# A change to a kernel

A Trainium2 kernel in raw Bass for eight cores. Each change is traced through the code before it is run; then its result is given, and at the end why.

## The inputs

The reference program's inputs, by name, type and shape, before any split over the cores:

~~~text
x: float32 [16, 512, 512]
ctx_1024: float32 [16, 512, 512]
g_xattn: float32 [1]
g_ffn: float32 [1]
L0_ffn_w1: float32 [2048, 512]
L0_ffn_b1: float32 [2048]
L0_ffn_w2: float32 [512, 2048]
L0_ffn_b2: float32 [512]
~~~

## The kernel

This version passes the check below. Parts that the changes do not touch are left out, as marked.

~~~python
from contextlib import ExitStack
import numpy as np
import concourse.bass as bass
from concourse import mybir
ALU = mybir.AluOpType
ACT = mybir.ActivationFunctionType
F32 = mybir.dt.float32
BF16 = mybir.dt.bfloat16
F16 = mybir.dt.float16
F8 = mybir.dt.float8e4
CORES = 8
P = 128
HEADS = 16
LOCAL = 128
NEG = -1e9
EPS = 1e-5
BLK = 4
DC = 4
GRP = 4
GROUPS = HEADS // GRP
PAIRS = HEADS // 2
HALF = 2
BIG = 3.0e38
ROWS = 3 * (512 // HEADS)
QUERIES = 3
K_DIRECT, Q_DIRECT = 2, 1
PROBS = 2
PE_SUMS = 12
W1_STAGES = 4
W2_PIECES = 16
EXP_LAG = 2
NMAX_LAG = GRP
NMAXT_LAG = GRP + 2
ROWS_LAG = GRP + 2
ST_LAG = 8
EXPT_LAG = ST_LAG + 1
SELECT_LAG = EXPT_LAG + GRP - 1
PV_LAG = ST_LAG + 6
ONES_LAG = PV_LAG + 1
PICK_AT = HEADS - GRP + ONES_LAG + 2
SPARE = 3 * P
LAST_PV = HEADS - GRP + PV_LAG
OUT_COPY_AT = LAST_PV + 1
OUT_AT = LAST_PV + 3
ATTN_AT = OUT_AT
X1_AT = ATTN_AT + 1
STATS2_AT = X1_AT + 1
NORM2_AT = STATS2_AT + 2
XT_AT = NORM2_AT + 1
QT_AT = -20
STATS1_AT, NORM1_AT, Q_HI_AT, Q_LO_AT = QT_AT - 8, QT_AT - 5, QT_AT - 4, QT_AT - 2
KT_AT = -24
K_HI_AT, K_LO_AT = KT_AT - 6, KT_AT - 5
FFN_AT = HEADS * (HALF - 1) + XT_AT + 2
FFN1_RATE, FFN2_RATE = 8, 4
WARM_UP = {K_HI_AT: 7, QT_AT + 1: 3}
FILLED = range(40)
W1_AT, W1_STEP = 8, 4
W2_AT, W2_STEP = FFN_AT - 4, 2
BULK_AT = 16
def window(qb):
    lo, hi = max(0, qb - 1), min(BLK - 1, qb + 1)
    return lo, hi - lo + 1, (lo - qb + 1) * P
def key_due(t, at, blocks):
    return [n for n in range(blocks) if t == at + (2 if n == 1 else HEADS * n)]
def query_due(t, at, blocks):
    return [n for n in range(blocks) if t == at + HEADS * n + (7 if n == 1 else 0)]
def head(t, lag, blocks):
    s = t - lag
    return [(s // HEADS, s % HEADS, s)] if 0 <= s < HEADS * blocks else []
def unit(t, lag, blocks):
    return [(n, h // GRP, s // GRP) for n, h, s in head(t, lag, blocks) if h % GRP == 0]
def flamingo_block(nc, x, ctx_in, g_xattn, g_ffn, w1t, b1t, w2t, b2, picks, out):
    NB, N, D = x.shape
    FT = w1t.shape[0]
    F = FT * P
    DH = D // HEADS
    SCALE = float(DH) ** -0.5
    BLOCKS = NB * BLK
    HALVES = BLOCKS // HALF
    FFN1_SLOTS = FT * 3 * DC // FFN1_RATE
    FFN2_SLOTS = FT // FFN2_RATE
    FFN_SLOTS = FFN1_SLOTS + HALF * FFN2_SLOTS
    assert N == BLK * P and D == DC * P and F == FT * P and FFN_SLOTS == HALF * HEADS
    def due(t, at):
        return [n for n in range(BLOCKS) if t == HEADS * n + at]
    def ffn1_done_at(s, f):
        return FFN_AT + FFN_SLOTS * s + (3 * DC * (f + 1) - 1) // FFN1_RATE
    def ffn2_done_at(n):
        return FFN_AT + FFN_SLOTS * (n // HALF) + FFN1_SLOTS + FFN2_SLOTS * (n % HALF + 1) - 1
    def sums_on_pe(u):
        return u < PE_SUMS
    def ones_due(t):
        return [u for n, g, u in unit(t, ONES_LAG, BLOCKS) if sums_on_pe(u)]
    def picks_due(t):
        return [n for n in range(BLOCKS) if t == HEADS * n + PICK_AT and sums_on_pe(GROUPS * n)]
    T_TILES = [t for t in range(FFN_AT + FFN_SLOTS * HALVES) if head(t, ST_LAG, BLOCKS) or ones_due(t)]
    S_TILES = [t for t in range(FFN_AT + FFN_SLOTS * HALVES) if head(t, 0, BLOCKS) or picks_due(t)]
    CLOCK = range(K_HI_AT, FFN_AT + FFN_SLOTS * HALVES + 4)
    with ExitStack() as stack:
        def sb(name, shape, dt):
            return stack.enter_context(nc.sbuf_tensor(name, shape, dt))
        def bank(name):
            return stack.enter_context(nc.psum_tensor(name, [P, 512], F32))
        def sem(name):
            return stack.enter_context(nc.semaphore(name))
        ctx_sb = [sb(f"ctx_sb{b}", [P, BLK, D], F32) for b in range(NB)]
        x1 = [sb(f"x1_{b}", [P, BLK, D], F32) for b in range(NB)]
        norm1 = sb("norm1", [P, D], F32)
        norm2 = sb("norm2", [P, 2, D], F32)
        q_split = sb("q_split", [P, 2, HEADS, 2, DH], F16)
        k_split = sb("k_split", [P, 2, HEADS, 2, DH], F16)
        queries = sb("queries", [P, QUERIES, HEADS, P], F16)
        keys = sb("keys", [P, BLK, HEADS, P], F16)
        packed_k = sb("packed_k", [P, PAIRS, P], F16)
        packed_q = sb("packed_q", [P, PAIRS, P], F16)
# ... lines 117 to 131 left out
        ident = sb("ident", [P, P], F32)
# ... lines 133 to 141 left out
        stats1 = sb("stats1", [P, BLOCKS, 6], F32)
        aggr1 = sb("aggr1", [P, BLOCKS, 2], F32)
        veps1 = sb("veps1", [P, BLOCKS], F32)
        rstd1 = sb("rstd1", [P, BLOCKS], F32)
# ... lines 146 to 149 left out
        mhalf = sb("mhalf", [P, 1], F32)
        s_bank = [bank(f"s_bank{i}") for i in range(2)]
        t_bank = [bank(f"t_bank{i}") for i in range(2)]
        f_bank = [bank(f"f_bank{i}") for i in range(2)]
        o_bank = bank("o_bank")
        m_bank = bank("m_bank")
# ... lines 156 to 159 left out
        x_landed = [sem(f"x_landed{n}") for n in range(BLOCKS)]
        ctx_landed = [sem(f"ctx_landed{n}") for n in range(BLOCKS)]
# ... lines 162 to 165 left out
        stats1_done, aggr1_done, veps1_done = sem("stats1_done"), sem("aggr1_done"), sem("veps1_done")
        rstd1_done, norm1_done = sem("rstd1_done"), sem("norm1_done")
        q_hi_done, q_lo_done = sem("q_hi_done"), sem("q_lo_done")
        k_hi_done, k_lo_done = sem("k_hi_done"), sem("k_lo_done")
        qT_done, q_even, q_odd = sem("qT_done"), sem("q_even"), sem("q_odd")
        kT_done, k_even, k_odd = sem("kT_done"), sem("k_even"), sem("k_odd")
        q_packed, k_packed = sem("q_packed"), sem("k_packed")
        q_rows = [sem(f"q_rows{i}") for i in range(QUERIES)]
        k_rows = [sem(f"k_rows{i}") for i in range(BLK)]
        scores_done, max_done, exp_done = sem("scores_done"), sem("max_done"), sem("exp_done")
# ... lines 176 to 185 left out
        x_rows = x.rearrange("b (t p) d -> (b t) p d", p=P)
        out_rows = out.rearrange("b (t p) d -> (b t) p d", p=P)
        ctx_rows = ctx_in.rearrange("b (t p) d -> (b t) p d", p=P)
        def x1_of(n):
            return x1[n // BLK][:, n % BLK, :]
        def ctx_of(n):
            return ctx_sb[n // BLK][:, n % BLK, :]
        def by_head(rows):
            return rows.rearrange("p (h d) -> p h d", h=HEADS)
        def place(h):
            return h % 2 * PAIRS + h // 2
        def group_of(block, g):
            return block.rearrange("p (o e) t -> p o e t", o=2)[:, :, g * GRP // 2:(g + 1) * GRP // 2, :]
        def nmax_broadcast():
            rows = m_bank[ROWS:P, :].bitcast(F16)[:, 0:P]
            return rows.unsqueeze(1).unsqueeze(1).broadcast_to([P - ROWS, 2, GRP // 2, P])
        def k_rows_of(n):
            return 16 * sum(1 if i < K_DIRECT else 4 for i in range(n % BLK, n + 1, BLK))
        def q_rows_of(n):
            return 16 * sum(1 if i < Q_DIRECT else 4 for i in range(n % QUERIES, n + 1, QUERIES))
        def xt_of(xt, n):
            return xt[:, :, n // HALF % 2, n % HALF, :]
# ... lines 208 to 212 left out
        def last_select(u):
            return sum(1 for v, _, _ in selects if v <= u)
        def width_of(u):
            return window(u // GROUPS % BLK)[1]
        def w1_tile(f):
            return slice(None), slice(None), slice(f * P, (f + 1) * P)
        def w1_stage(f):
            i = f % W1_STAGES
            quarter = FT // 4
            buffer = (hq[:, (i + 1) * quarter:(i + 2) * quarter].rearrange("p f s t -> p (f s t)") if i < 3
                      else y16[:].rearrange("p t d -> p (t d)"))
            return buffer.bitcast(F32).rearrange("p (c o) -> p c o", c=DC)
        def w2_stage(k):
            return y[:, k % 2, :]
# ... lines 227 to 232 left out
            jobs += [(t, 2, "qT", n) for n in query_due(t, QT_AT, BLOCKS)]
        jobs += [(GRP * u + NMAXT_LAG, 3, "nmaxT", u) for u in range(BLOCKS * GROUPS)]
        jobs.sort()
        def split_bank(kind, n):
            return {("kT", 0): o_bank, ("kT", 1): f_bank[0], ("qT", 0): m_bank}.get((kind, n), m_bank)[:].bitcast(F16)
        block = stack.enter_context(nc.Block())
        @block.sync
        def _(sp):
            sp.dma_start(ctx_of(0), ctx_rows[0]).then_inc(ctx_landed[0], 16)
            sp.dma_start(x1_of(0), x_rows[0]).then_inc(x_landed[0], 16)
            for n in range(1, BLK):
                sp.dma_start(ctx_of(n), ctx_rows[n]).then_inc(ctx_landed[n], 16)
                sp.dma_start(x1_of(n), x_rows[n]).then_inc(x_landed[n], 16)
                if n == 1:
                    for kb in range(2):
                        sp.dma_start(keys[ROWS:P, kb, :, :], picks).then_inc(picks_landed[kb], 16)
                elif n == 2:
                    for kb in range(2, BLK):
                        sp.dma_start(keys[ROWS:P, kb, :, :], picks).then_inc(picks_landed[kb], 16)
            for i, gate in enumerate((g_xattn, g_ffn)):
                sp.dma_start(gates[:, i:i + 1], gate.rearrange("(a n) -> a n", a=1).broadcast_to([P, 1])).then_inc(small_in, 16)
            sp.dma_start(b1_sb[:], b1t).then_inc(small_in, 16)
            sp.dma_start(norm2[:, 1, :], b2.rearrange("(a n) -> a n", a=1).broadcast_to([P, D])).then_inc(small_in, 16)
            for t in CLOCK:
                for n in key_due(t, KT_AT + 2, BLOCKS):
                    if n >= K_DIRECT:
                        sp.wait_ge(k_packed, n - K_DIRECT + 1)
                        if n >= BLK:
                            sp.wait_ge(st_done, HEADS * (n - 2))
                        for odd in range(2):
                            to = keys[:, n % BLK, odd * PAIRS:(odd + 1) * PAIRS, :]
                            for rows, hi in ((slice(0, 2 * DH), 0), (slice(2 * DH, 3 * DH), DH)):
                                at = 2 * DH * odd + hi
                                sp.dma_start(to[rows], packed_k[at:at + rows.stop - rows.start]).then_inc(k_rows[n % BLK], 16)
                for n in query_due(t, QT_AT + 2, BLOCKS):
                    if n >= Q_DIRECT:
                        sp.wait_ge(q_packed, n - Q_DIRECT + 1)
                        if n >= QUERIES:
                            sp.wait_ge(st_done, HEADS * (n - QUERIES + 1))
                        for odd in range(2):
                            to = queries[:, n % QUERIES, odd * PAIRS:(odd + 1) * PAIRS, :]
                            for rows in (slice(0, 2 * DH), slice(2 * DH, 3 * DH)):
                                at = 2 * DH * odd
                                sp.dma_start(to[rows], packed_q[at:at + rows.stop - rows.start]).then_inc(q_rows[n % QUERIES], 16)
                for n in range(BLK, BLOCKS):
                    if t == BULK_AT + n - BLK:
                        sp.dma_start(x1_of(n), x_rows[n]).then_inc(x_landed[n], 16)
                        sp.dma_start(ctx_of(n), ctx_rows[n]).then_inc(ctx_landed[n], 16)
                for f in range(FT):
                    if t == W1_AT + W1_STEP * (f - W1_STAGES) + 2:
                        if f >= W1_STAGES:
                            sp.wait_ge(w1_lo_done, 2 * (f - W1_STAGES + 1))
                        sp.dma_start(w1_stage(f), w1t[f]).then_inc(w1_landed[f % W1_STAGES], 16)
                for k in range(W2_PIECES):
                    if t == W2_AT + W2_STEP * (k - 2) + 1:
                        if k >= 2:
                            sp.wait_ge(w2_done, k - 1)
                        sp.dma_start(w2_stage(k), w2t[k]).then_inc(w2_landed[k % 2], 16)
                for n in range(BLOCKS):
                    if t == ffn2_done_at(n) + 2:
                        sp.wait_ge(y_done, n + 1)
                        sp.dma_start(out_rows[n], y[:, n % HALF, :]).then_inc(stored[n % HALF], 16)
            for q in stored:
                sp.wait_ge(q, 16 * HALVES)
        @block.gpsimd
        def _(pool):
            nc.gpsimd.memset(ident[:], 0.0).then_inc(consts_ready, 1)
            nc.gpsimd.memset(ident16[:], 0.0).then_inc(consts_ready, 1)
            nc.gpsimd.memset(mask[:], 0.0).then_inc(consts_ready, 1)
            nc.gpsimd.memset(mhalf[:], -0.5).then_inc(consts_ready, 1)
            pool.wait_ge(consts_ready, 4)
            for eye in (ident, ident16):
                nc.gpsimd.affine_select(out=eye[:], in_=eye[:], compare_op=ALU.not_equal, fill=1.0, base=0,
                                        pattern=[[-1, P]], channel_multiplier=1).then_inc(consts_ready, 1)
            nc.gpsimd.affine_select(out=mask[:], in_=mask[:], compare_op=ALU.is_ge, fill=NEG / SCALE, base=0,
                                    pattern=[[1, 3 * P]], channel_multiplier=-1).then_inc(consts_ready, 1)
            pool.wait_ge(consts_ready, 7)
            nc.gpsimd.affine_select(out=mask[:], in_=mask[:], compare_op=ALU.is_ge, fill=NEG / SCALE, base=2 * LOCAL,
                                    pattern=[[-1, 3 * P]], channel_multiplier=1).then_inc(consts_ready, 1)
            nc.gpsimd.memset(ones[:], 1.0).then_inc(ones_ready, 1)
            nc.gpsimd.memset(nmax[:], 0.0).then_inc(nmax_ready, 1)
            for t in CLOCK:
                for n in key_due(t, K_LO_AT, BLOCKS):
                    pool.wait_ge(k_hi_done, n + 1)
                    nc.gpsimd.tensor_tensor(k_split[:, n % 2, :, 0, :], by_head(ctx_of(n)), k_split[:, n % 2, :, 1, :],
                                            ALU.subtract).then_inc(k_lo_done, 1)
                for n in due(t, STATS2_AT):
                    pool.wait_ge(veps2_done, n + 1)
                    nc.gpsimd.tensor_tensor(rstd2[:, n:n + 1], veps2[:, n:n + 1], mhalf[:], ALU.pow).then_inc(rstd2_done, 1)
                for n in query_due(t, STATS1_AT, BLOCKS):
                    pool.wait_ge(veps1_done, n + 1)
                    nc.gpsimd.tensor_tensor(rstd1[:, n:n + 1], veps1[:, n:n + 1], mhalf[:], ALU.pow).then_inc(rstd1_done, 1)
                for n, g, u in unit(t, SELECT_LAG, BLOCKS):
                    pool.wait_ge(expt_done, GRP * (u + 1))
                    for v, col, before in selects:
                        if v == u:
                            corner = probs_t[:, u % PROBS, :, col:col + P]
                            nc.gpsimd.affine_select(out=corner, in_=corner, compare_op=ALU.is_ge, fill=0.0, base=0,
                                                    pattern=[[0, GRP], [-1 if before else 1, P]],
                                                    channel_multiplier=1 if before else -1).then_inc(sel_done, 1)
                for n in query_due(t, Q_LO_AT, BLOCKS):
                    if n >= 2:
                        pool.wait_ge(q_hi_done, n + 1)
                        nc.gpsimd.tensor_tensor(q_split[:, n % 2, :, 1, :], by_head(norm1[:]),
                                                q_split[:, n % 2, :, 0, :], ALU.subtract).then_inc(q_lo_done, 1)
                for k in range(W2_PIECES):
                    if t == W2_AT + W2_STEP * k:
                        pool.wait_ge(w2_landed[k % 2], 16 * (k // 2 + 1))
                        nc.gpsimd.tensor_copy(w2_q[:, k, :], w2_stage(k), saturate=False).then_inc(w2_done, 1)
                for f in range(FT):
                    for part in range(2):
                        if t == W1_AT + W1_STEP * f + 1 + part:
                            pool.wait_ge(w1_hi_done, f + 1)
                            rows = slice(part * DC // 2, (part + 1) * DC // 2)
                            nc.gpsimd.tensor_tensor(w1_lo[w1_tile(f)][:, rows], w1_stage(f)[:, rows],
                                                    w1_hi[w1_tile(f)][:, rows], ALU.subtract
                                                    ).then_inc(w1_lo_done, 1)
        @block.scalar
        def _(act):
            for t in CLOCK:
                for s in range(HALVES):
                    for f in range(FT):
                        if t == ffn1_done_at(s, f) + 1:
                            act.wait_ge(ffn1_done, s * FT + f + 1)
                            if s == 0 and f in (FT // 4, FT // 2, 3 * FT // 4):
                                act.wait_ge(w1_lo_done, 2 * (FT - W1_STAGES + 4 * f // FT))
                            nc.scalar.activation(hq[:, f, s % 2, :], f_bank[(f + 1) % 2][:, 0:HALF * P], ACT.Relu,
                                                 bias=b1_sb[:, f:f + 1], saturate=False).then_inc(hq_done, 1)
                if t == 12:
                    act.wait_ge(small_in, 64)
                    nc.scalar.activation(tg[:], gates[:], ACT.Tanh).then_inc(gates_ready, 1)
                if t - 1 in T_TILES:
# ... lines 365 to 398 left out
                for n, g, u in unit(t, ROWS_LAG, BLOCKS):
                    if sums_on_pe(u):
                        act.wait_ge(nmaxT_done, u + 1)
                        nc.scalar.activation(
                            group_of(queries[ROWS:P, n % QUERIES], g), nmax_broadcast(), ACT.Copy).then_inc(nmax_rows, 1)
                for n in query_due(t, Q_HI_AT, BLOCKS):
                    act.wait_ge(norm1_done, n + 1)
                    if n >= 2:
                        act.wait_ge(qT_done, n - 1)
                    nc.scalar.activation(q_split[:, n % 2, :, 0, :], by_head(norm1[:]), ACT.Copy).then_inc(q_hi_done, 1)
                for n in key_due(t, KT_AT + 1, BLOCKS):
                    if n < K_DIRECT:
                        act.wait_ge(kT_done, n + 1)
                        nc.scalar.activation(keys[0:2 * DH, n, PAIRS:HEADS, :],
                            split_bank("kT", n)[2 * DH:4 * DH].rearrange("p (h t) -> p h t", h=PAIRS), ACT.Copy).then_inc(k_odd, 1)
                for n in query_due(t, QT_AT + 1, BLOCKS):
                    if n < Q_DIRECT:
                        act.wait_ge(qT_done, n + 1)
                        nc.scalar.activation(queries[0:2 * DH, n, PAIRS:HEADS, :],
                            split_bank("qT", n)[2 * DH:4 * DH].rearrange("p (h t) -> p h t", h=PAIRS), ACT.Copy).then_inc(q_odd, 1)
                for n in key_due(t, K_HI_AT, BLOCKS):
                    act.wait_ge(ctx_landed[n], 16)
                    if n >= 2:
                        act.wait_ge(kT_done, n - 1)
                    nc.scalar.activation(k_split[:, n % 2, :, 1, :], by_head(ctx_of(n)), ACT.Copy).then_inc(k_hi_done, 1)
        @block.vector
        def _(dve):
            for t in CLOCK:
                for n in key_due(t, KT_AT + 1, BLOCKS):
                    if n < K_DIRECT:
                        dve.wait_ge(kT_done, n + 1)
                        nc.vector.tensor_copy(keys[0:2 * DH, n, 0:PAIRS, :],
                            split_bank("kT", n)[0:2 * DH].rearrange("p (h t) -> p h t", h=PAIRS)).then_inc(k_even, 1)
                    else:
                        dve.wait_ge(kT_done, n + 1)
                        if n > K_DIRECT:
                            dve.wait_ge(k_rows[(n - 1) % BLK], k_rows_of(n - 1))
                        nc.vector.tensor_copy(packed_k[:], split_bank("kT", n).rearrange("p (h t) -> p h t", h=PAIRS)
                            ).then_inc(k_packed, 1)
                if t == KT_AT + 4:
                    dve.wait_ge(k_even, 1)
                    dve.wait_ge(k_odd, 1)
                    nc.vector.tensor_copy(keys[2 * DH:3 * DH, 0], keys[DH:2 * DH, 0]).then_inc(k_rows[0], 16)
                for n in query_due(t, QT_AT + 1, BLOCKS):
                    if n < Q_DIRECT:
                        dve.wait_ge(qT_done, n + 1)
                        nc.vector.tensor_copy(queries[0:2 * DH, n, 0:PAIRS, :],
                            split_bank("qT", n)[0:2 * DH].rearrange("p (h t) -> p h t", h=PAIRS)).then_inc(q_even, 1)
                    else:
                        dve.wait_ge(qT_done, n + 1)
                        if n > Q_DIRECT:
                            dve.wait_ge(q_rows[(n - 1) % QUERIES], q_rows_of(n - 1))
                        nc.vector.tensor_copy(packed_q[:], split_bank("qT", n).rearrange("p (h t) -> p h t", h=PAIRS)
                            ).then_inc(q_packed, 1)
                if t == QT_AT + 1:
                    dve.wait_ge(k_even, 2)
                    dve.wait_ge(k_odd, 2)
                    nc.vector.tensor_copy(keys[2 * DH:3 * DH, 1], keys[DH:2 * DH, 1]).then_inc(k_rows[1], 16)
                if t == QT_AT + 2:
                    dve.wait_ge(q_even, 1)
                    dve.wait_ge(q_odd, 1)
                    nc.vector.tensor_copy(queries[2 * DH:3 * DH, 0], queries[0:DH, 0]).then_inc(q_rows[0], 16)
                if t == 0:
                    dve.wait_ge(consts_ready, 8)
                if t == 14:
                    dve.wait_ge(small_in, 64)
                    nc.vector.tensor_copy(b2_q[:], norm2[:, 1, :]).then_inc(b2_ready, 1)
                for n in due(t, OUT_COPY_AT):
                    dve.wait_ge(pv_done, GROUPS * (n + 1))
                    if n > 0:
                        dve.wait_ge(outT_done, n)
                    nc.vector.tensor_copy(out_t[:], o_bank[:]).then_inc(out_copied, 1)
                for n in due(t, STATS2_AT):
                    dve.wait_ge(x1_done, n + 1)
# ... lines 473 to 505 left out
                if t in S_TILES:
# ... lines 507 to 524 left out
                    for n in picks_due(t):
                        dve.wait_ge(sums_picked, n + 1)
                        if n > 0:
                            dve.wait_ge(attn_done, n)
                        nc.vector.reciprocal(rsum[:], tile[:, SPARE:SPARE + HEADS]).then_inc(rsum_done, 1)
                for n in due(t, ATTN_AT):
                    if not sums_on_pe(GROUPS * n):
                        dve.wait_ge(attn_done, n)
                        dve.wait_ge(exp_done, HEADS * (n + 1) - GRP * PE_SUMS)
                        nc.vector.reciprocal(rsum[:], sums[:, n, :]).then_inc(rsum_done, 1)
                    dve.wait_ge(rsum_done, n + 1)
                    dve.wait_ge(outT_done, n + 1)
                    if n > 0:
                        dve.wait_ge(x1_done, n)
                    nc.vector.tensor_tensor(by_head(attn[:]), by_head(m_bank[:]),
                                            rsum[:].unsqueeze(2).broadcast_to([P, HEADS, DH]), ALU.mult).then_inc(attn_done, 1)
                for n in due(t, X1_AT):
                    dve.wait_ge(attn_done, n + 1)
# ... lines 543 to 546 left out
                for n in range(BLOCKS):
                    if t == ffn2_done_at(n) + 2:
# ... lines 549 to 551 left out
                        nc.vector.scalar_tensor_tensor(out=y[:, n % HALF, :], in0=y16[:, n % HALF, :], scalar=tg[:, 1:2],
                                                       in1=x1_of(n), op0=ALU.mult, op1=ALU.add).then_inc(y_done, 1)
                for n in query_due(t, STATS1_AT, BLOCKS):
                    dve.wait_ge(x_landed[n], 16)
                    nc.vector.bn_stats(stats1[:, n, :], x1_of(n)).then_inc(stats1_done, 1)
                for n in query_due(t, STATS1_AT, BLOCKS):
                    dve.wait_ge(stats1_done, n + 1)
                    nc.vector.bn_aggr(aggr1[:, n, :], stats1[:, n, :]).then_inc(aggr1_done, 1)
                for n in query_due(t, STATS1_AT, BLOCKS):
                    dve.wait_ge(aggr1_done, n + 1)
                    nc.vector.tensor_scalar(veps1[:, n:n + 1], aggr1[:, n, 1:2], EPS, None, ALU.add).then_inc(veps1_done, 1)
                for n in query_due(t, NORM1_AT, BLOCKS):
                    dve.wait_ge(rstd1_done, n + 1)
                    if n > 0:
                        dve.wait_ge(q_lo_done, n)
                    nc.vector.tensor_scalar(norm1[:], x1_of(n), aggr1[:, n, 0:1],
                                            rstd1[:, n:n + 1], ALU.subtract, ALU.mult).then_inc(norm1_done, 1)
                for n, g, u in unit(t, NMAX_LAG, BLOCKS):
                    if not sums_on_pe(u):
                        dve.wait_ge(nmax_hi_done, u - PE_SUMS + 1)
                        nc.vector.scalar_tensor_tensor(out=nmax[:, u % 2, GRP:2 * GRP], in0=nbias[:, GRP * u:GRP * (u + 1)],
                                                       scalar=1 / SCALE, in1=nmax[:, u % 2, 0:GRP], op0=ALU.mult,
                                                       op1=ALU.subtract).then_inc(nmax_done, 1)
                for n in query_due(t, Q_LO_AT, BLOCKS):
                    if n < 2:
                        dve.wait_ge(q_hi_done, n + 1)
                        nc.vector.tensor_tensor(q_split[:, n % 2, :, 1, :], by_head(norm1[:]),
                                                q_split[:, n % 2, :, 0, :], ALU.subtract).then_inc(q_lo_done, 1)
        @block.tensor
        def _(pe):
            pe.wait_ge(consts_ready, 6)
            def wait_m_bank(i):
                if i >= 3:
                    _, _, kind, n = jobs[i - 1]
                    if kind == "kT":
                        pe.wait_ge(k_packed, n - K_DIRECT + 1)
                    elif kind == "qT" and n < Q_DIRECT:
                        pe.wait_ge(q_even, n + 1)
                        pe.wait_ge(q_odd, n + 1)
                    elif kind == "qT":
                        pe.wait_ge(q_packed, n - Q_DIRECT + 1)
                    elif kind == "out":
                        pe.wait_ge(attn_done, n + 1)
                    elif kind == "nmaxT":
                        pe.wait_ge(nmax_rows, n + 1)
                    else:
                        pe.wait_ge(xt_lo_done, n + 1)
            def wait_t_bank(k):
                if k >= 2:
                    for _, _, m in head(T_TILES[k - 2], ST_LAG, BLOCKS):
                        pe.wait_ge(expt_done, m + 1)
                    for u in ones_due(T_TILES[k - 2]):
                        pe.wait_ge(sums_copied, u + 1)
            def transpose_pairs(to, split):
                for pair in range(PAIRS):
                    last = nc.tensor.transpose(to[:, pair * P:(pair + 1) * P],
                                               split[:, 2 * pair:2 * pair + 2].rearrange("p h a d -> p (h a d)"), ident16[:])
                return last
            def m_bank_jobs(t, place):
                for i, (at, when, kind, n) in enumerate(jobs):
                    if (at, when) != (t, place):
                        continue
                    wait_m_bank(i)
                    if kind == "kT":
                        pe.wait_ge(k_lo_done, n + 1)
                        transpose_pairs(split_bank(kind, n), k_split[:, n % 2]).then_inc(kT_done, 1)
                    elif kind == "qT":
                        pe.wait_ge(q_lo_done, n + 1)
                        transpose_pairs(split_bank(kind, n), q_split[:, n % 2]).then_inc(qT_done, 1)
                    elif kind == "nmaxT":
                        if sums_on_pe(n):
                            pe.wait_ge(max_done, GRP * (n + 1))
                        else:
                            pe.wait_ge(nmax_done, n - PE_SUMS + 1)
                        nc.tensor.transpose(m_bank[ROWS:P, :].bitcast(F16)[:, 0:P], nmax[:, n % 2, :],
                                            ident16[:]).then_inc(nmaxT_done, 1)
                    else:
                        if kind == "out":
                            pe.wait_ge(out_copied, n + 1)
                        else:
                            pe.wait_ge(norm2_done, n + 1)
                        src = out_t[:] if kind == "out" else norm2[:, n % 2, :]
                        for c in range(DC):
                            last = nc.tensor.transpose(m_bank[:, c * P:(c + 1) * P], src[:, c * P:(c + 1) * P], ident[:])
                        last.then_inc(outT_done if kind == "out" else xT_done, 1)
            def ffn(t, part):
# ... lines 638 to 658 left out
                else:
# ... lines 660 to 669 left out
                                                start=(f == 0), stop=(f == FT - 1))
                    if f == FT - 1:
                        last.then_inc(ffn2_done, 1)
            for t in CLOCK:
                m_bank_jobs(t, 0)
                if t in T_TILES:
                    k = T_TILES.index(t)
                    tile = t_bank[k % 2]
                    wait_t_bank(k)
                for n, h, m in head(t, ST_LAG, BLOCKS):
# ... lines 680 to 685 left out
                    for j in range(width):
                        last = nc.tensor.matmul(tile[:, j * P:(j + 1) * P], keys[:, lo + j, place(h), :],
                                                queries[:, n % QUERIES, place(h), :], start=True, stop=True)
                    last.then_inc(st_done, 1)
                for _ in range(WARM_UP.get(t, 0)):
                    nc.tensor.matmul(f_bank[1][:, 0:P], ident[:], ident[:], start=True, stop=True)
                if t in FILLED:
                    nc.tensor.matmul(f_bank[1][:], ident16[:], ident16[:].unsqueeze(1).broadcast_to([P, 4, P]),
                                     start=True, stop=True)
                if t in S_TILES:
                    k = S_TILES.index(t)
# ... lines 697 to 702 left out
                    for n in picks_due(t):
                        pe.wait_ge(sums_copied, GROUPS * (n + 1))
                        for g in range(GROUPS):
                            last = nc.tensor.matmul(tile[:, SPARE + g * GRP:SPARE + (g + 1) * GRP], sums_t[:, g * P:(g + 1) * P],
                                                    ident[:, 0:P:DH], start=True, stop=True)
                        last.then_inc(sums_picked, 1)
                for n, h, m in head(t, 0, BLOCKS):
                    b, qb = divmod(n, BLK)
                    lo, width, _ = window(qb)
                    if h == 0:
                        pe.wait_ge(q_rows[n % QUERIES], q_rows_of(n))
                        for kb in range(0 if qb == 0 else qb + 1, lo + width):
                            pe.wait_ge(k_rows[kb], k_rows_of(b * BLK + kb))
                    nc.tensor.matmul(tile[:, 0:width * P], queries[0:ROWS, n % QUERIES, place(h), :],
                                     keys[0:ROWS, lo:lo + width, place(h), :], start=True, stop=True).then_inc(scores_done, 1)
                ffn(t, 0)
                m_bank_jobs(t, 1)
# ... lines 720 to 749 left out
def kernel(**inputs):
# ... lines 751 to 769 left out
    for name, a in arrays.items():
        shape = (per_core,) + a.shape[1:] if name in own else a.shape
        args.append(nc.dram_tensor(f"in_{name}", shape, mybir.dt.from_np(a.dtype), kind="ExternalInput").ap())
    args.append(nc.dram_tensor("out_y", (per_core,) + arrays["x"].shape[1:], F32, kind="ExternalOutput").ap())
# ... lines 774 to 781 left out
~~~

## The check

Each version is built for the chip and then run in the instruction-level simulator with its race detector on. The run must end, and the outputs must be finite and agree with the reference within bounds. A version can fail by a data race, a semaphore race, a deadlock, NaN or inf, wrong values, a read of memory that it has not written, or a refusal by the build. The simulator fills memory that was never written with NaN and refuses most reads of bytes that still belong to an earlier tile.

## Change 1, to the kernel above

~~~diff
--- before.py
+++ after.py
@@ -48,13 +48,14 @@
 NORM2_AT = STATS2_AT + 2
 XT_AT = NORM2_AT + 1
 QT_AT = -20
-STATS1_AT, NORM1_AT, Q_HI_AT, Q_LO_AT = QT_AT - 8, QT_AT - 5, QT_AT - 4, QT_AT - 2
+STATS1_AT, NORM1_AT, Q_HI_AT, Q_LO_AT = QT_AT - 7, QT_AT - 5, QT_AT - 4, QT_AT - 2
 KT_AT = -24
 K_HI_AT, K_LO_AT = KT_AT - 6, KT_AT - 5
+Q1_LATER = 11
 FFN_AT = HEADS * (HALF - 1) + XT_AT + 2
 FFN1_RATE, FFN2_RATE = 8, 4
-WARM_UP = {K_HI_AT: 7, QT_AT + 1: 3}
-FILLED = range(40)
+WARM_UP = 14
+FILLED = range(4, 40)
 W1_AT, W1_STEP = 8, 4
 W2_AT, W2_STEP = FFN_AT - 4, 2
 BULK_AT = 16
@@ -62,9 +63,9 @@
     lo, hi = max(0, qb - 1), min(BLK - 1, qb + 1)
     return lo, hi - lo + 1, (lo - qb + 1) * P
 def key_due(t, at, blocks):
-    return [n for n in range(blocks) if t == at + (2 if n == 1 else HEADS * n)]
+    return [n for n in range(K_DIRECT, blocks) if t == at + HEADS * n]
 def query_due(t, at, blocks):
-    return [n for n in range(blocks) if t == at + HEADS * n + (7 if n == 1 else 0)]
+    return [n for n in range(Q_DIRECT, blocks) if t == at + HEADS * n + (Q1_LATER if n == 1 else 0)]
 def head(t, lag, blocks):
     s = t - lag
     return [(s // HEADS, s % HEADS, s)] if 0 <= s < HEADS * blocks else []
@@ -96,7 +97,7 @@
         return [n for n in range(BLOCKS) if t == HEADS * n + PICK_AT and sums_on_pe(GROUPS * n)]
     T_TILES = [t for t in range(FFN_AT + FFN_SLOTS * HALVES) if head(t, ST_LAG, BLOCKS) or ones_due(t)]
     S_TILES = [t for t in range(FFN_AT + FFN_SLOTS * HALVES) if head(t, 0, BLOCKS) or picks_due(t)]
-    CLOCK = range(K_HI_AT, FFN_AT + FFN_SLOTS * HALVES + 4)
+    CLOCK = range(0, FFN_AT + FFN_SLOTS * HALVES + 4)
     with ExitStack() as stack:
         def sb(name, shape, dt):
             return stack.enter_context(nc.sbuf_tensor(name, shape, dt))
@@ -169,6 +170,11 @@
         k_hi_done, k_lo_done = sem("k_hi_done"), sem("k_lo_done")
         qT_done, q_even, q_odd = sem("qT_done"), sem("q_even"), sem("q_odd")
         kT_done, k_even, k_odd = sem("kT_done"), sem("k_even"), sem("k_odd")
+        k_lo_first, kT_first, k_rows_first = sem("k_lo_first"), sem("kT_first"), sem("k_rows_first")
+        q_hi_first, q_lo_first, qT_first = sem("q_hi_first"), sem("q_lo_first"), sem("qT_first")
+        q_rows_first = sem("q_rows_first")
+        k_even_first, k_odd_first = sem("k_even_first"), sem("k_odd_first")
+        q_even_first, q_odd_first = sem("q_even_first"), sem("q_odd_first")
         q_packed, k_packed = sem("q_packed"), sem("k_packed")
         q_rows = [sem(f"q_rows{i}") for i in range(QUERIES)]
         k_rows = [sem(f"k_rows{i}") for i in range(BLK)]
@@ -233,13 +239,25 @@
             jobs += [(t, 2, "qT", n) for n in query_due(t, QT_AT, BLOCKS)]
         jobs += [(GRP * u + NMAXT_LAG, 3, "nmaxT", u) for u in range(BLOCKS * GROUPS)]
         jobs.sort()
-        def split_bank(kind, n):
-            return {("kT", 0): o_bank, ("kT", 1): f_bank[0], ("qT", 0): m_bank}.get((kind, n), m_bank)[:].bitcast(F16)
+        def split_rows(bank):
+            return bank[:].bitcast(F16).rearrange("p (h t) -> p h t", h=PAIRS)
+        FIRST, SECOND = slice(0, PAIRS // 2), slice(PAIRS // 2, PAIRS)
+        def heads_of(pairs):
+            return slice(2 * pairs.start, 2 * pairs.stop)
+        def early_bank(kind, n, pairs):
+            banks = {("qT", 0): (m_bank, f_bank[1]), ("kT", 0): (o_bank, t_bank[0]), ("kT", 1): (f_bank[0], t_bank[1])}
+            return banks[kind, n][0 if pairs == FIRST else 1]
+        def even_rows(kind, n, pairs):
+            return split_rows(early_bank(kind, n, pairs))[0:2 * DH, pairs]
+        def odd_rows(kind, n, pairs):
+            return split_rows(early_bank(kind, n, pairs))[2 * DH:4 * DH, pairs]
+        def both(block, pairs):
+            return block.rearrange("p (o e) t -> p o e t", o=2)[:, :, pairs, :]
         block = stack.enter_context(nc.Block())
         @block.sync
         def _(sp):
+            sp.dma_start(x1_of(0), x_rows[0]).then_inc(x_landed[0], 16)
             sp.dma_start(ctx_of(0), ctx_rows[0]).then_inc(ctx_landed[0], 16)
-            sp.dma_start(x1_of(0), x_rows[0]).then_inc(x_landed[0], 16)
             for n in range(1, BLK):
                 sp.dma_start(ctx_of(n), ctx_rows[n]).then_inc(ctx_landed[n], 16)
                 sp.dma_start(x1_of(n), x_rows[n]).then_inc(x_landed[n], 16)
@@ -279,7 +297,7 @@
                         sp.dma_start(x1_of(n), x_rows[n]).then_inc(x_landed[n], 16)
                         sp.dma_start(ctx_of(n), ctx_rows[n]).then_inc(ctx_landed[n], 16)
                 for f in range(FT):
-                    if t == W1_AT + W1_STEP * (f - W1_STAGES) + 2:
+                    if t == max(0, W1_AT + W1_STEP * (f - W1_STAGES) + 2):
                         if f >= W1_STAGES:
                             sp.wait_ge(w1_lo_done, 2 * (f - W1_STAGES + 1))
                         sp.dma_start(w1_stage(f), w1t[f]).then_inc(w1_landed[f % W1_STAGES], 16)
@@ -311,6 +329,16 @@
                                     pattern=[[-1, 3 * P]], channel_multiplier=1).then_inc(consts_ready, 1)
             nc.gpsimd.memset(ones[:], 1.0).then_inc(ones_ready, 1)
             nc.gpsimd.memset(nmax[:], 0.0).then_inc(nmax_ready, 1)
+            def k_lo(n):
+                pool.wait_ge(k_hi_done, n + 1)
+                for pairs, done in ((FIRST, k_lo_first), (SECOND, k_lo_done)):
+                    hs = heads_of(pairs)
+                    nc.gpsimd.tensor_tensor(k_split[:, n, hs, 0, :], by_head(ctx_of(n))[:, hs], k_split[:, n, hs, 1, :],
+                                            ALU.subtract).then_inc(done, 1)
+            pool.wait_ge(veps1_done, 1)
+            nc.gpsimd.tensor_tensor(rstd1[:, 0:1], veps1[:, 0:1], mhalf[:], ALU.pow).then_inc(rstd1_done, 1)
+            k_lo(0)
+            k_lo(1)
             for t in CLOCK:
                 for n in key_due(t, K_LO_AT, BLOCKS):
                     pool.wait_ge(k_hi_done, n + 1)
@@ -349,6 +377,29 @@
                                                     ).then_inc(w1_lo_done, 1)
         @block.scalar
         def _(act):
+            def k_hi(n):
+                act.wait_ge(ctx_landed[n], 16)
+                nc.scalar.activation(k_split[:, n, :, 1, :], by_head(ctx_of(n)), ACT.Copy).then_inc(k_hi_done, 1)
+            def q_odd_copy(pairs, ready, done):
+                act.wait_ge(ready, 1)
+                nc.scalar.activation(queries[0:2 * DH, 0, PAIRS:HEADS, :][:, pairs], odd_rows("qT", 0, pairs),
+                                     ACT.Copy).then_inc(done, 1)
+            def k_odd_copy(n, pairs, ready, done):
+                act.wait_ge(ready, n + 1)
+                nc.scalar.activation(keys[0:2 * DH, n, PAIRS:HEADS, :][:, pairs], odd_rows("kT", n, pairs),
+                                     ACT.Copy).then_inc(done, 1)
+            k_hi(0)
+            act.wait_ge(norm1_done, 1)
+            for pairs, done in ((FIRST, q_hi_first), (SECOND, q_hi_done)):
+                hs = heads_of(pairs)
+                nc.scalar.activation(q_split[:, 0, hs, 0, :], by_head(norm1[:])[:, hs], ACT.Copy).then_inc(done, 1)
+            k_hi(1)
+            q_odd_copy(FIRST, qT_first, q_odd_first)
+            k_odd_copy(0, FIRST, kT_first, k_odd_first)
+            k_odd_copy(1, FIRST, kT_first, k_odd_first)
+            q_odd_copy(SECOND, qT_done, q_odd)
+            k_odd_copy(0, SECOND, kT_done, k_odd)
+            k_odd_copy(1, SECOND, kT_done, k_odd)
             for t in CLOCK:
                 for s in range(HALVES):
                     for f in range(FT):
@@ -406,58 +457,61 @@
                     if n >= 2:
                         act.wait_ge(qT_done, n - 1)
                     nc.scalar.activation(q_split[:, n % 2, :, 0, :], by_head(norm1[:]), ACT.Copy).then_inc(q_hi_done, 1)
-                for n in key_due(t, KT_AT + 1, BLOCKS):
-                    if n < K_DIRECT:
-                        act.wait_ge(kT_done, n + 1)
-                        nc.scalar.activation(keys[0:2 * DH, n, PAIRS:HEADS, :],
-                            split_bank("kT", n)[2 * DH:4 * DH].rearrange("p (h t) -> p h t", h=PAIRS), ACT.Copy).then_inc(k_odd, 1)
-                for n in query_due(t, QT_AT + 1, BLOCKS):
-                    if n < Q_DIRECT:
-                        act.wait_ge(qT_done, n + 1)
-                        nc.scalar.activation(queries[0:2 * DH, n, PAIRS:HEADS, :],
-                            split_bank("qT", n)[2 * DH:4 * DH].rearrange("p (h t) -> p h t", h=PAIRS), ACT.Copy).then_inc(q_odd, 1)
                 for n in key_due(t, K_HI_AT, BLOCKS):
                     act.wait_ge(ctx_landed[n], 16)
-                    if n >= 2:
-                        act.wait_ge(kT_done, n - 1)
+                    act.wait_ge(kT_done, n - 1)
                     nc.scalar.activation(k_split[:, n % 2, :, 1, :], by_head(ctx_of(n)), ACT.Copy).then_inc(k_hi_done, 1)
         @block.vector
         def _(dve):
+            def q_even_copy(pairs, ready, done):
+                dve.wait_ge(ready, 1)
+                nc.vector.tensor_copy(queries[0:2 * DH, 0, 0:PAIRS, :][:, pairs], even_rows("qT", 0, pairs)).then_inc(done, 1)
+            def k_even_copy(n, pairs, ready, done):
+                dve.wait_ge(ready, n + 1)
+                nc.vector.tensor_copy(keys[0:2 * DH, n, 0:PAIRS, :][:, pairs], even_rows("kT", n, pairs)).then_inc(done, 1)
+            def q_third_rows(pairs, even, odd, done, by):
+                dve.wait_ge(even, 1)
+                dve.wait_ge(odd, 1)
+                nc.vector.tensor_copy(both(queries[2 * DH:3 * DH, 0], pairs), both(queries[0:DH, 0], pairs)).then_inc(done, by)
+            def k_third_rows(n, pairs, even, odd, done, by):
+                dve.wait_ge(even, n + 1)
+                dve.wait_ge(odd, n + 1)
+                nc.vector.tensor_copy(both(keys[2 * DH:3 * DH, n], pairs), both(keys[DH:2 * DH, n], pairs)).then_inc(done, by)
+            dve.wait_ge(x_landed[0], 16)
+            nc.vector.bn_stats(stats1[:, 0, :], x1_of(0)).then_inc(stats1_done, 1)
+            dve.wait_ge(stats1_done, 1)
+            nc.vector.bn_aggr(aggr1[:, 0, :], stats1[:, 0, :]).then_inc(aggr1_done, 1)
+            dve.wait_ge(aggr1_done, 1)
+            nc.vector.tensor_scalar(veps1[:, 0:1], aggr1[:, 0, 1:2], EPS, None, ALU.add).then_inc(veps1_done, 1)
+            dve.wait_ge(rstd1_done, 1)
+            nc.vector.tensor_scalar(norm1[:], x1_of(0), aggr1[:, 0, 0:1],
+                                    rstd1[:, 0:1], ALU.subtract, ALU.mult).then_inc(norm1_done, 1)
+            dve.wait_ge(norm1_done, 1)
+            for pairs, ready, done in ((FIRST, q_hi_first, q_lo_first), (SECOND, q_hi_done, q_lo_done)):
+                hs = heads_of(pairs)
+                dve.wait_ge(ready, 1)
+                nc.vector.tensor_tensor(q_split[:, 0, hs, 1, :], by_head(norm1[:])[:, hs], q_split[:, 0, hs, 0, :],
+                                        ALU.subtract).then_inc(done, 1)
+            q_even_copy(FIRST, qT_first, q_even_first)
+            k_even_copy(0, FIRST, kT_first, k_even_first)
+            q_third_rows(FIRST, q_even_first, q_odd_first, q_rows_first, 1)
+            k_third_rows(0, FIRST, k_even_first, k_odd_first, k_rows_first, 1)
+            k_even_copy(1, FIRST, kT_first, k_even_first)
+            k_third_rows(1, FIRST, k_even_first, k_odd_first, k_rows_first, 1)
+            q_even_copy(SECOND, qT_done, q_even)
             for t in CLOCK:
                 for n in key_due(t, KT_AT + 1, BLOCKS):
-                    if n < K_DIRECT:
-                        dve.wait_ge(kT_done, n + 1)
-                        nc.vector.tensor_copy(keys[0:2 * DH, n, 0:PAIRS, :],
-                            split_bank("kT", n)[0:2 * DH].rearrange("p (h t) -> p h t", h=PAIRS)).then_inc(k_even, 1)
-                    else:
-                        dve.wait_ge(kT_done, n + 1)
-                        if n > K_DIRECT:
-                            dve.wait_ge(k_rows[(n - 1) % BLK], k_rows_of(n - 1))
-                        nc.vector.tensor_copy(packed_k[:], split_bank("kT", n).rearrange("p (h t) -> p h t", h=PAIRS)
-                            ).then_inc(k_packed, 1)
-                if t == KT_AT + 4:
-                    dve.wait_ge(k_even, 1)
-                    dve.wait_ge(k_odd, 1)
-                    nc.vector.tensor_copy(keys[2 * DH:3 * DH, 0], keys[DH:2 * DH, 0]).then_inc(k_rows[0], 16)
+                    dve.wait_ge(kT_done, n + 1)
+                    if n > K_DIRECT:
+                        dve.wait_ge(k_rows[(n - 1) % BLK], k_rows_of(n - 1))
+                    nc.vector.tensor_copy(packed_k[:], split_rows(m_bank)
+                        ).then_inc(k_packed, 1)
                 for n in query_due(t, QT_AT + 1, BLOCKS):
-                    if n < Q_DIRECT:
-                        dve.wait_ge(qT_done, n + 1)
-                        nc.vector.tensor_copy(queries[0:2 * DH, n, 0:PAIRS, :],
-                            split_bank("qT", n)[0:2 * DH].rearrange("p (h t) -> p h t", h=PAIRS)).then_inc(q_even, 1)
-                    else:
-                        dve.wait_ge(qT_done, n + 1)
-                        if n > Q_DIRECT:
-                            dve.wait_ge(q_rows[(n - 1) % QUERIES], q_rows_of(n - 1))
-                        nc.vector.tensor_copy(packed_q[:], split_bank("qT", n).rearrange("p (h t) -> p h t", h=PAIRS)
-                            ).then_inc(q_packed, 1)
-                if t == QT_AT + 1:
-                    dve.wait_ge(k_even, 2)
-                    dve.wait_ge(k_odd, 2)
-                    nc.vector.tensor_copy(keys[2 * DH:3 * DH, 1], keys[DH:2 * DH, 1]).then_inc(k_rows[1], 16)
-                if t == QT_AT + 2:
-                    dve.wait_ge(q_even, 1)
-                    dve.wait_ge(q_odd, 1)
-                    nc.vector.tensor_copy(queries[2 * DH:3 * DH, 0], queries[0:DH, 0]).then_inc(q_rows[0], 16)
+                    dve.wait_ge(qT_done, n + 1)
+                    if n > Q_DIRECT:
+                        dve.wait_ge(q_rows[(n - 1) % QUERIES], q_rows_of(n - 1))
+                    nc.vector.tensor_copy(packed_q[:], split_rows(m_bank)
+                        ).then_inc(q_packed, 1)
                 if t == 0:
                     dve.wait_ge(consts_ready, 8)
                 if t == 14:
@@ -527,6 +581,13 @@
                         if n > 0:
                             dve.wait_ge(attn_done, n)
                         nc.vector.reciprocal(rsum[:], tile[:, SPARE:SPARE + HEADS]).then_inc(rsum_done, 1)
+                if t in range(K_DIRECT):
+                    k_even_copy(t, SECOND, kT_done, k_even)
+                if t == K_DIRECT:
+                    q_third_rows(SECOND, q_even, q_odd, q_rows[0], 16)
+                if t - K_DIRECT - 1 in range(K_DIRECT):
+                    n = t - K_DIRECT - 1
+                    k_third_rows(n, SECOND, k_even, k_odd, k_rows[n], 16)
                 for n in due(t, ATTN_AT):
                     if not sums_on_pe(GROUPS * n):
                         dve.wait_ge(attn_done, n)
@@ -557,13 +618,11 @@
                 for n in query_due(t, STATS1_AT, BLOCKS):
                     dve.wait_ge(stats1_done, n + 1)
                     nc.vector.bn_aggr(aggr1[:, n, :], stats1[:, n, :]).then_inc(aggr1_done, 1)
-                for n in query_due(t, STATS1_AT, BLOCKS):
                     dve.wait_ge(aggr1_done, n + 1)
                     nc.vector.tensor_scalar(veps1[:, n:n + 1], aggr1[:, n, 1:2], EPS, None, ALU.add).then_inc(veps1_done, 1)
                 for n in query_due(t, NORM1_AT, BLOCKS):
                     dve.wait_ge(rstd1_done, n + 1)
-                    if n > 0:
-                        dve.wait_ge(q_lo_done, n)
+                    dve.wait_ge(q_lo_done, n)
                     nc.vector.tensor_scalar(norm1[:], x1_of(n), aggr1[:, n, 0:1],
                                             rstd1[:, n:n + 1], ALU.subtract, ALU.mult).then_inc(norm1_done, 1)
                 for n, g, u in unit(t, NMAX_LAG, BLOCKS):
@@ -581,13 +640,13 @@
         def _(pe):
             pe.wait_ge(consts_ready, 6)
             def wait_m_bank(i):
-                if i >= 3:
+                if i == 0:
+                    pe.wait_ge(q_even_first, 1)
+                    pe.wait_ge(q_odd_first, 1)
+                else:
                     _, _, kind, n = jobs[i - 1]
                     if kind == "kT":
                         pe.wait_ge(k_packed, n - K_DIRECT + 1)
-                    elif kind == "qT" and n < Q_DIRECT:
-                        pe.wait_ge(q_even, n + 1)
-                        pe.wait_ge(q_odd, n + 1)
                     elif kind == "qT":
                         pe.wait_ge(q_packed, n - Q_DIRECT + 1)
                     elif kind == "out":
@@ -597,14 +656,17 @@
                     else:
                         pe.wait_ge(xt_lo_done, n + 1)
             def wait_t_bank(k):
-                if k >= 2:
+                if k < 2:
+                    pe.wait_ge(k_even, k + 1)
+                    pe.wait_ge(k_odd, k + 1)
+                else:
                     for _, _, m in head(T_TILES[k - 2], ST_LAG, BLOCKS):
                         pe.wait_ge(expt_done, m + 1)
                     for u in ones_due(T_TILES[k - 2]):
                         pe.wait_ge(sums_copied, u + 1)
-            def transpose_pairs(to, split):
-                for pair in range(PAIRS):
-                    last = nc.tensor.transpose(to[:, pair * P:(pair + 1) * P],
+            def transpose_pairs(to, split, pairs=slice(0, PAIRS)):
+                for pair in range(pairs.start, pairs.stop):
+                    last = nc.tensor.transpose(split_rows(to)[:, pair],
                                                split[:, 2 * pair:2 * pair + 2].rearrange("p h a d -> p (h a d)"), ident16[:])
                 return last
             def m_bank_jobs(t, place):
@@ -614,10 +676,10 @@
                     wait_m_bank(i)
                     if kind == "kT":
                         pe.wait_ge(k_lo_done, n + 1)
-                        transpose_pairs(split_bank(kind, n), k_split[:, n % 2]).then_inc(kT_done, 1)
+                        transpose_pairs(m_bank, k_split[:, n % 2]).then_inc(kT_done, 1)
                     elif kind == "qT":
                         pe.wait_ge(q_lo_done, n + 1)
-                        transpose_pairs(split_bank(kind, n), q_split[:, n % 2]).then_inc(qT_done, 1)
+                        transpose_pairs(m_bank, q_split[:, n % 2]).then_inc(qT_done, 1)
                     elif kind == "nmaxT":
                         if sums_on_pe(n):
                             pe.wait_ge(max_done, GRP * (n + 1))
@@ -670,6 +732,17 @@
                                                 start=(f == 0), stop=(f == FT - 1))
                     if f == FT - 1:
                         last.then_inc(ffn2_done, 1)
+            for _ in range(WARM_UP):
+                nc.tensor.matmul(f_bank[1][:, 0:P], ident[:], ident[:], start=True, stop=True)
+            for n, pairs, q_lo, q_done, k_lo, k_done in ((0, FIRST, q_lo_first, qT_first, k_lo_first, kT_first),
+                                                         (0, SECOND, q_lo_done, qT_done, k_lo_done, kT_done),
+                                                         (1, FIRST, None, None, k_lo_first, kT_first),
+                                                         (1, SECOND, None, None, k_lo_done, kT_done)):
+                if n < Q_DIRECT:
+                    pe.wait_ge(q_lo, n + 1)
+                    transpose_pairs(early_bank("qT", n, pairs), q_split[:, n], pairs).then_inc(q_done, 1)
+                pe.wait_ge(k_lo, n + 1)
+                transpose_pairs(early_bank("kT", n, pairs), k_split[:, n], pairs).then_inc(k_done, 1)
             for t in CLOCK:
                 m_bank_jobs(t, 0)
                 if t in T_TILES:
@@ -687,9 +760,10 @@
                         last = nc.tensor.matmul(tile[:, j * P:(j + 1) * P], keys[:, lo + j, place(h), :],
                                                 queries[:, n % QUERIES, place(h), :], start=True, stop=True)
                     last.then_inc(st_done, 1)
-                for _ in range(WARM_UP.get(t, 0)):
-                    nc.tensor.matmul(f_bank[1][:, 0:P], ident[:], ident[:], start=True, stop=True)
                 if t in FILLED:
+                    if t == FILLED.start:
+                        pe.wait_ge(q_even, 1)
+                        pe.wait_ge(q_odd, 1)
                     nc.tensor.matmul(f_bank[1][:], ident16[:], ident16[:].unsqueeze(1).broadcast_to([P, 4, P]),
                                      start=True, stop=True)
                 if t in S_TILES:
@@ -709,7 +783,10 @@
                 for n, h, m in head(t, 0, BLOCKS):
                     b, qb = divmod(n, BLK)
                     lo, width, _ = window(qb)
-                    if h == 0:
+                    if m == 0:
+                        pe.wait_ge(q_rows_first, 1)
+                        pe.wait_ge(k_rows_first, K_DIRECT)
+                    if h == (HEADS // 2 if n == 0 else 0):
                         pe.wait_ge(q_rows[n % QUERIES], q_rows_of(n))
                         for kb in range(0 if qb == 0 else qb + 1, lo + width):
                             pe.wait_ge(k_rows[kb], k_rows_of(b * BLK + kb))
~~~

### Trace

1. Hunks in order.
- Constants: `STATS1_AT` becomes -27; `Q1_LATER = 11`; `WARM_UP = 14`; `FILLED = range(4, 40)`.
- `key_due` starts at `K_DIRECT` = 2, `query_due` at `Q_DIRECT` = 1; `CLOCK` starts at 0.
- Eleven new semaphores ending in `_first`.
- `split_bank` gives way to `split_rows`, `early_bank`, `even_rows`, `odd_rows`, `both`; six half-blocks sit in m_bank, f_bank[1], o_bank, t_bank[0], f_bank[0], t_bank[1].
- Sync: x block 0 loads before ctx block 0; the w1 DMA time is clamped to 0.
- Pool, act, dve and PE get straight-line prologues for q0, k0, k1, in halves `FIRST` (pairs 0-3) and `SECOND` (pairs 4-7).
- DVE runs the SECOND k copies at t=0,1 and third rows at t=2,3,4.
- `wait_m_bank`, `wait_t_bank`, FILLED and the scores get new waits.

2. Does the later clock drop an event? Query 1 falls at `at + 27`: stats 0, norm 2, hi 3, lo 5, transpose 7, pack 8, DMA 9. Query 2 (`at + 32`): 5, 7, 8, 10, 12, 13, 14. Key 2: hi 2, lo 3, transpose 8, pack 9, DMA 10. All are at or above 0. The w1 DMAs for f=0,1 would be at -6 and -2; `max(0, ...)` keeps them, f=2,3 stay at 2 and 6. Visible W2, BULK and FFN times are positive. Nothing printed is lost.

3. Can the prologues deadlock? DVE: `x_landed[0]`, stats, aggr, veps1_done=1. Pool then makes rstd1_done=1. DVE makes norm1_done=1. Act does `k_hi(0)` before waiting for norm1, then q_hi FIRST and SECOND, then `k_hi(1)`. Pool `k_lo(0)` needs k_hi_done 1, `k_lo(1)` needs 2; both come from act without pool's later work. After `consts_ready` 6, PE waits only on q_lo_first, k_lo_first, q_lo_done and k_lo_done. Act's six odd copies need only PE. DVE's first third rows need `q_odd_first` 1, `k_odd_first` 1 and 2, all made by act from FIRST data. No cycle.

4. Semaphore counts. kT_done is 1 and 2 after the two SECOND key transposes, so key 2 waits for 3 at t=9. qT_done is 1, query 1 waits for 2 at t=8. q_hi_done: 1, then 2 at t=3; q_lo_done: 1 from SECOND, then 2 at t=5. k_rows_first reaches `K_DIRECT` = 2. q_rows[0] and k_rows[0], k_rows[1] each gain 16 once, matching `q_rows_of(0)` and `k_rows_of(0)`, `k_rows_of(1)` = 16. Later DMA increments to q_rows[0] need st_done 16, after PE's t=8 wait. Each level has one fixed maker.

5. Are half-blocks enough for the first scores? `place(h)` maps heads 0-7 to columns 0-3 and 8-11. `both(..., FIRST)` covers exactly these for rows 64:96, and `even_rows`/`odd_rows` fill rows 0:64 in columns 0-3 and 8-11. DVE raises q_rows_first after q_even_first and q_odd_first; k_rows_first=2 implies k_even_first=2 and k_odd_first=2. PE waits for both at m == 0. Head 8 uses column 4; the wait `h == (HEADS // 2 if n == 0 else 0)` at t=8 takes q_rows[0], k_rows[0], k_rows[1]. The transposed scores of m=0 start at t=8 on column 0 (FIRST); m=8 runs at t=16, after that wait. Every element is written before its read.

6. Do SECOND writes at t=0..4 overlap PE's reads of heads 0-7? Writes hit columns 4-7 and 12-15; reads hit 0-3 and 8-11. The moving pattern `keys[0:ROWS, lo:lo+width, place(h), :]` jumps over the other columns. The printed `group_of` writes into queries interleave with PE reads in the same strided manner. Bytes are disjoint.

7. PSUM banks. DH = 32, so DVE reads partitions 0-63 and act 64-127: different quadrants, which the Trainium skill's PSUM page allows within one bank. Does PE write into a bank under a reader? The two halves of each block lie in different banks.
- m_bank: next write is nmaxT 0 at t=6, job index 0, which waits `q_even_first`, `q_odd_first`.
- f_bank[1]: warm-up writes precede the transpose on PE's own queue, where matmuls complete in program order. FILLED starts at t=4 behind `q_even` 1 and `q_odd` 1.
- t_bank[0], t_bank[1]: T_TILES 0 and 1 are t=8 and 9, behind k_even, k_odd at 1 and 2, raised by the very copies that read them.
- o_bank and f_bank[0]: their readers are covered by k_rows_first ≥ 2 at t=0, well before PV at t=14 and FFN_AT = 52.

8. Job order: nmaxT0 at 6, qT1 at 7, kT2 at 8, nmaxT1 at 10, qT2 at 12. qT1 waits nmax_rows 1 from act t=6; kT2 waits q_packed 1 from the top of DVE's t=8; nmaxT1 waits k_packed 1 from DVE t=9, which needs kT_done 3 from PE t=8. DVE's t=7 norm of query 2 needs q_lo_done 2 and rstd1_done 3 (pool t=5). The chain moves forward. The construction of `jobs` is partly left out, but its printed qT entries use `query_due`.

9. Could a slot be overwritten early? norm1 for n=1 at t=2 waits q_lo_done 1; that copy followed q_hi_done 1 and the FIRST copy on DVE's strict FIFO, so all readers are past. `k_hi` of key 2 at act t=2 waits `kT_done` ≥ 1, raised after both halves of k_split slot 0 were transposed. Key 3 waits for 2. q_hi for n=2 waits qT_done 1, raised after both q_split slot 0 halves. These close on their waits.

10. Same-engine reads after writes on DVE: aggr after stats1_done, veps1 after aggr1_done, norm1 read after norm1_done, third rows after k_even/q_even. Pool's pow reads mhalf after consts_ready 4. A missing self-wait was the suspicion; each is printed.

11. Operands: even and odd copies have 64 partitions by 4 by 128 on both sides; `both` gives 32 x 2 x 4 x 128 on both sides; the transposes write F16 into unit-stride aligned 128-element slices, where the skill's pairing rule is harmless. Pool touches no PSUM. Eleven more semaphores are a small addition.

12. Main loop stalls: DVE at t=0 may wait for the first scores, which need only FIRST data already produced; PE's t=4 wait needs q_even and q_odd, both from the prologues; PE's t=8 wait for k_rows needs DVE t=4, which needs scores no later than t=4. None closes a loop.

13. Forecast: no fault traced. The riskiest new access is the SECOND key half kept in t_bank[0] and t_bank[1] and read inside the main loop; `wait_t_bank` with `k_even`, `k_odd` at `k + 1` closes it. Remaining doubt lies in the omitted lines and the strided overlap in keys.

Verdict before the run: it passes the check (chance of passing: 85 in 100).

### Result

The version passed the check. It also gave the right result on a Trainium2 chip.

## Why change 1 passed

A near version failed with a data race:

~~~text
PsumBankConflict: PSUM bank conflict (core 0): DVE READ(m_bank) and the earlier PE WRITE(m_bank) both use PSUM bank 7, partitions 0-31, and nothing orders them: the earlier instruction is PE instruction #26 and engine DVE is only synchronized with PE instructions through #18.
Prior Instruction I-2145 :  PE Matmult out=[dt.float16@m_bank_set+896:[[1024, 128], [1, 128]]] in=[dt.float16@ident16_set:[[128, 128], [1, 128]], dt.float16@q_split_set+896:[[2048, 128], [1, 128]]] start_tensor_calc=True stop_tensor_calc=True is_transpose=True tile_size=(128, 128) tile_position=(0, 0)  update:S[qT_done]++1
[cut]
~~~

From that version to this one (the hunks that bear on the fault; 5 others are left out):

~~~diff
--- before.py
+++ after.py
@@ -52,9 +52,9 @@
 KT_AT = -24
 K_HI_AT, K_LO_AT = KT_AT - 6, KT_AT - 5
-Q1_LATER = 12
+Q1_LATER = 11
 FFN_AT = HEADS * (HALF - 1) + XT_AT + 2
 FFN1_RATE, FFN2_RATE = 8, 4
 WARM_UP = 14
-FILLED = range(40)
+FILLED = range(4, 40)
 W1_AT, W1_STEP = 8, 4
 W2_AT, W2_STEP = FFN_AT - 4, 2
@@ -240,15 +240,16 @@
         jobs += [(GRP * u + NMAXT_LAG, 3, "nmaxT", u) for u in range(BLOCKS * GROUPS)]
         jobs.sort()
-        def split_bank(kind, n):
-            return {("kT", 0): o_bank, ("kT", 1): f_bank[0], ("qT", 0): m_bank}.get((kind, n), m_bank)[:].bitcast(F16)
+        def split_rows(bank):
+            return bank[:].bitcast(F16).rearrange("p (h t) -> p h t", h=PAIRS)
         FIRST, SECOND = slice(0, PAIRS // 2), slice(PAIRS // 2, PAIRS)
         def heads_of(pairs):
             return slice(2 * pairs.start, 2 * pairs.stop)
-        def columns_of(pairs):
-            return slice(2 * DH * pairs.start, 2 * DH * pairs.stop)
+        def early_bank(kind, n, pairs):
+            banks = {("qT", 0): (m_bank, f_bank[1]), ("kT", 0): (o_bank, t_bank[0]), ("kT", 1): (f_bank[0], t_bank[1])}
+            return banks[kind, n][0 if pairs == FIRST else 1]
         def even_rows(kind, n, pairs):
-            return split_bank(kind, n)[0:2 * DH].rearrange("p (h t) -> p h t", h=PAIRS)[:, pairs]
+            return split_rows(early_bank(kind, n, pairs))[0:2 * DH, pairs]
         def odd_rows(kind, n, pairs):
-            return split_bank(kind, n)[2 * DH:4 * DH].rearrange("p (h t) -> p h t", h=PAIRS)[:, pairs]
+            return split_rows(early_bank(kind, n, pairs))[2 * DH:4 * DH, pairs]
         def both(block, pairs):
             return block.rearrange("p (o e) t -> p o e t", o=2)[:, :, pairs, :]
@@ -641,6 +642,6 @@
             def wait_m_bank(i):
                 if i == 0:
-                    pe.wait_ge(q_even, 1)
-                    pe.wait_ge(q_odd, 1)
+                    pe.wait_ge(q_even_first, 1)
+                    pe.wait_ge(q_odd_first, 1)
                 else:
                     _, _, kind, n = jobs[i - 1]
@@ -656,5 +657,8 @@
                         pe.wait_ge(xt_lo_done, n + 1)
             def wait_t_bank(k):
-                if k >= 2:
+                if k < 2:
+                    pe.wait_ge(k_even, k + 1)
+                    pe.wait_ge(k_odd, k + 1)
+                else:
                     for _, _, m in head(T_TILES[k - 2], ST_LAG, BLOCKS):
                         pe.wait_ge(expt_done, m + 1)
@@ -737,7 +741,7 @@
                 if n < Q_DIRECT:
                     pe.wait_ge(q_lo, n + 1)
-                    transpose_pairs(split_bank("qT", n), q_split[:, n], pairs).then_inc(q_done, 1)
+                    transpose_pairs(early_bank("qT", n, pairs), q_split[:, n], pairs).then_inc(q_done, 1)
                 pe.wait_ge(k_lo, n + 1)
-                transpose_pairs(split_bank("kT", n), k_split[:, n], pairs).then_inc(k_done, 1)
+                transpose_pairs(early_bank("kT", n, pairs), k_split[:, n], pairs).then_inc(k_done, 1)
             for t in CLOCK:
                 m_bank_jobs(t, 0)
@@ -758,4 +762,7 @@
                     last.then_inc(st_done, 1)
                 if t in FILLED:
+                    if t == FILLED.start:
+                        pe.wait_ge(q_even, 1)
+                        pe.wait_ge(q_odd, 1)
                     nc.tensor.matmul(f_bank[1][:], ident16[:], ident16[:].unsqueeze(1).broadcast_to([P, 4, P]),
                                      start=True, stop=True)
~~~

The weak point is the PE prologue. PE transposes the SECOND query pairs without waiting for DVE's and ScalarE's copies of the FIRST pairs, which wait only for `qT_first`. What keeps this right is `early_bank`: `("qT", 0): (m_bank, f_bank[1])` puts the halves in different banks, and both key blocks are divided likewise.

The near version used `split_bank` for both halves. Its failing write is at `m_bank_set+896`, which is pair 7 (7 × 128), and it raises `qT_done`, so it is the last SECOND transpose. PE #26 recounts as 14 warm-ups, 4 q FIRST, 4 k FIRST and 4 q SECOND. The #18 known to DVE is the last q FIRST transpose. The reader is likely `q_even_copy(FIRST, ...)`, since the printed part of the message does not name that instruction: it is the DVE read of `m_bank` that waits for `qT_first` and comes before any wait on `kT_first`.

Disjoint columns do not help. The deciding rule, in the message and on the Trainium skill's PSUM page, goes by bank and quadrant.

The borrowed banks then need guards before reuse:
- `wait_t_bank` waits for `k_even` and `k_odd` at `k + 1`.
- FILLED starts at 4, behind `q_even` and `q_odd`.
- `wait_m_bank(0)` needs only the FIRST copies.

What happens without these guards was not run.

The trace in hindsight. The forecast was right. Step 7 decided it: it asked whether PE writes under a reader, answered that the two halves of each block lie in different banks, and then closed each bank's next write with a wait. The recount holds: query 1 at +27, first T tiles at 8 and 9, `FFN_AT` = 52, eleven new semaphores, and job times 6, 7, 8, 10, 12.

Step 8 rests partly on the left-out start of `jobs`. The last step kept two doubts, omitted lines and strided overlap in `keys`, and the pass settles both for this version. It called the `t_bank` reuse the riskiest access, while the near run failed on `m_bank` within the prologue, a place step 7 had also covered.

To carry over. When a PSUM block is handed over in halves so that copies overlap later transposes, check that the halves sit in different banks or in different quadrants of one bank (disjoint columns are not enough), and that each borrowed bank's next write waits for the copies out of it.
